# A change to a kernel

A Trainium2 kernel in raw Bass. Each change is traced through the code before it is run; then its result is given, and at the end why.

## The inputs

The reference program's inputs, by name, type and shape:

~~~text
x: float32 [8, 256, 256]
ctx_2048: float32 [8, 77, 512]
mask_BxS2_ik0: int32 [8, 77]
mask_BxS2_if0: int32 [8, 77]
L0_xattn_b: float32 [1]
L0_ffn_gate_w: float32 [256, 8]
L0_ffn_Wg: float32 [8, 256, 704]
L0_ffn_Wu: float32 [8, 256, 704]
L0_ffn_Wd: float32 [8, 704, 256]
L0_ffn_Sg: float32 [256, 352]
L0_ffn_Su: float32 [256, 352]
L0_ffn_Sd: float32 [352, 256]
L1_xattn_W_in: float32 [256, 256]
L1_xattn_b_in: float32 [256]
L1_xattn_g_res: float32 [256]
L1_xattn_g_init: float32 [512]
L1_ffn_gate_w: float32 [32, 256]
L1_ffn_e_bias: float32 [32]
L1_ffn_up_w: float32 [32, 128, 256]
L1_ffn_down_w: float32 [32, 256, 128]
L1_ffn_shared_up_w: float32 [512, 256]
L1_ffn_shared_down_w: float32 [256, 512]
~~~

## The kernel

This version passes the check below. Parts that the changes do not touch are left out, as marked.

~~~python
from contextlib import ExitStack
import numpy as np
# ... lines 3 to 9 stand in the diff
ALU = mybir.AluOpType
ACT = mybir.ActivationFunctionType
AX = mybir.AxisListType
P = 128
B, S, D = 8, 256, 256
NT = B * S // P
NG = NT // 4
KV = 77
NH, DH = 8, 32
E0, I0, IS0 = 8, 704, 352
E1 = 32
# ... lines 21 to 33 stand in the diff
CL = CI + P
CT = CL + 77
CT2 = CT + 77
# ... lines 37 to 47 stand in the diff
    eps = np.float32(0.001)
    dt = -np.log(-np.expm1(-eps), dtype=np.float32)
    a = np.exp(-dt, dtype=np.float32)
    b = np.exp(-eps, dtype=np.float32)
    j = np.arange(KV)
    gap = j[None, :] - j[:, None]
    low = np.where(gap >= 0, np.float64(a) ** np.maximum(gap, 0), 0.0) * np.float64(b)
    c[:KV, CL:CL + KV] = np.where(low < 1e-37, 0.0, low)
    c[:KV, CT:CT + KV] = gap >= 0
    t = np.arange(S)
    for k in range(2):
        c[:, CT2 + k * S:CT2 + (k + 1) * S] = (np.arange(P)[:, None] + k * P) <= t[None, :]
# ... lines 60 to 71 stand in the diff
        self.sem, self.count, self.items, self.met = sem, 0, [], {}
    def __call__(self, fn, *after, sig=True):
        for w in after:
            if w is None:
                continue
            sem, value = w
            if self.met.get(sem.name, 0) < value:
                self.met[sem.name] = value
                self.items.append((None, sem, value))
        self.items.append((fn, self.sem if sig else None, 1))
        if sig:
            self.count += 1
        return (self.sem, self.count)
    def wait(self, w):
        sem, value = w
        if self.met.get(sem.name, 0) < value:
            self.met[sem.name] = value
            self.items.append((None, sem, value))
    def dma(self, fn, sem, value, *after):
        self(fn, *after, sig=False)
        self.items[-1] = (fn, sem, 16)
        return (sem, value)
    def issue(self, eng):
        for fn, sem, value in self.items:
            if fn is None:
                eng.wait_ge(sem, value)
            else:
                ins = fn(eng)
                if sem is not None:
                    ins.then_inc(sem, value)
def build(nc, x, ctxt, mask, plT, b0, gate0, w0, w0s, winT, b_in, g_res, g_init, gate1, e_bias, w1, consts, out):
    xd = x.rearrange("b (s p) d -> p (b s) d", p=P)
    od = out.rearrange("b (s p) d -> p (b s) d", p=P)
# ... lines 105 to 110 stand in the diff
        def sb(name, shape, dt=F32):
            return alloc(st, name, shape, dt)
        def sem(name):
            return st.enter_context(nc.semaphore(name))
        pe, act, dve, pool, sp = (Queue(sem("s_" + n)) for n in ("pe", "act", "dve", "pool", "sp"))
        X = sb("X", [P, NT, D])
        CC = sb("CC", [P, NC_])
        IDB = sb("IDB", [P, P], BF16)
        TRB = sb("TRB", [P, P], BF16)
        ONB = sb("ONB", [P, P], BF16)
        EB = sb("EB", [P, 32])
# ... lines 122 to 129 stand in the diff
        VE = sb("VE", [P, NT])
        RS = sb("RS", [P, NT])
        RT = sb("RT", [P, NT])
        RI = sb("RI", [P, NT], I32)
        RI2 = sb("RI2", [P, NT], I32)
# ... lines 135 to 139 left out
        PR = sb("PR", [P, 4, NT])
        SLOT = sb("SLOT", [P, 2, NT], U32)
        TAB = sb("TAB", [1, NBLK], I32)
        PB = st.enter_context(nc.psum_tensor("PB", [P, 8, 512], F32))
# ... lines 144 to 150 stand in the diff
        s_ga = [sem(f"s_ga{i}") for i in range(4)]
        ident = CC[:, CI:CI + P]
        one = ExitStack()
        WS = sb("WS", [P, WSH])
        WK = sb("WK", [P, 5152])
# ... lines 156 to 169 left out
        XNA = BIG[:, 4, 0:NT * D].rearrange("p (t d) -> p t d", t=NT)
# ... lines 171 to 173 left out
        def load(name, k, dst, src, q=sp, *after):
            return q.dma(lambda e: e.dma_start(dst, src), s_in[name], 16 * k, *after)
        t_x = [sp.dma(lambda e: e.dma_start(X[:, 0:4, :], xd[:, 0:4, :]), s_x[0], 16)] + [None] * (NG - 1)
        t_cc = load("cc", 1, CC[:], consts)
# ... lines 178 to 189 left out
        t_sm = (s_in["sm"], 64)
# ... lines 191 to 199 left out
        def rsqrt_steps(v, y, *after):
            n, m = v.shape[-1], v.shape[0]
            ri, ri2, rt = RI[0:m, 0:n], RI2[0:m, 0:n], RT[0:m, 0:n]
# ... lines 203 to 216 left out
        t_idb = dve(lambda e: e.tensor_copy(IDB[:], ident), t_cc)
        t_trb = dve(lambda e: e.tensor_copy(TRB[:], CC[:, CTR:CTR + P]), t_cc)
        t_onb = pool(lambda e: e.memset(ONB[:], 1.0))
# ... lines 220 to 248 left out
        def first_norm(g):
            for i in range(4 * g, 4 * g + 4):
                dve(lambda e, i=i: e.bn_stats(BNS[:, i % 4, :], X[:, i, :]), t_x[g], *bn[-4:])
            for i in range(4 * g, 4 * g + 4):
                t = dve(lambda e, i=i: e.bn_aggr(MV[:, i, :], BNS[:, i % 4, :]), (dve.sem, dve.count - 3))
# ... lines 254 to 292 left out
            F["sel"] = dve(lambda e: e.tensor_scalar(s, s, float(KV - 1), CC[0:KV, CJ:CJ + 1],
                                                     ALU.min, ALU.is_equal), F["b7"])
# ... lines 295 to 369 left out
            g["mx"] = dve(lambda e: e.tensor_reduce(M8[:], s, AX.X, ALU.max), g["s1"], tk(i - 1, "s2"))
# ... lines 371 to 473 left out
        def bc(ap, n):
            return ap.unsqueeze(len(ap.shape)).broadcast_to([*ap.shape, n])
        def iota(n, m=NT):
            return CC[:, CIO:CIO + n].unsqueeze(1).broadcast_to([P, m, n])
        LG0 = WK[:, 0:128].rearrange("p (t e) -> p t e", t=NT)
        m8 = WK[:, 128:256].rearrange("p (t e) -> p t e", t=NT)
        i8 = WK[:, 256:384].bitcast(U32).rearrange("p (t e) -> p t e", t=NT)
        if_ = WK[:, 384:512].rearrange("p (t e) -> p t e", t=NT)
# ... lines 482 to 493 left out
        def routing():
# ... lines 495 to 506 left out
            t_mm = dve(lambda e: e.tensor_tensor(MM, A1, A2, ALU.add), t1, t2)
# ... lines 508 to 546 left out
            Z["pr"] = dve(lambda e: e.tensor_tensor(PR[:, 1, :], PR[:, 3, :], PR[:, 0, :], ALU.mult), t)
        t_sc = [(s_sc[q], 16 * 8) for q in range(NG)]
        XS = WK[:, 1536:1536 + 768].rearrange("p (a d) -> p a d", a=3)
        SGB = WK[:, 2304:2304 + 704]
        HB = WK[:, 3008:3008 + 1536].rearrange("p (a c) -> p a c", a=2)
        XLATE = WK[:, 4544:5056].rearrange("p (a d) -> p a d", a=2)
# ... lines 553 to 558 left out
        R = [dict() for _ in items]
# ... lines 560 to 607 left out
        def turn_h(n):
            kind, i = items[n]
# ... lines 610 to 621 left out
        def down(n):
            kind, i = items[n]
            if kind == "b":
                def wsl(a, b):
                    return BIG[:, bass.ds(regs[i], 1), a:b].rearrange("p e c -> p (e c)")
                base, nch = 4 * I0, 6
            else:
                def wsl(a, b):
                    return WS[:, a:b]
                base, nch = 4 * IS0, 3
# ... lines 632 to 644 left out
        s_y2 = [sem(f"s_y{i}") for i in range(2)]
# ... lines 646 to 673 left out
                down(n - 1)
            next(steps0, None)
# ... lines 676 to 720 stand in the diff
            return (1, 3)[i % 2] if i < 4 else 2 + i % 2
        def gather(i):
            for k in range(2):
                t = pool.dma(lambda e, k=k: e.indirect_dma_start(
                    out=GY[:, i % 4, k, :], out_offset=None, in_=DY,
# ... lines 726 to 738 stand in the diff
        def combine(g):
            a, b = 4 * g, 4 * g + 4
            for i in range(a, b):
# ... lines 742 to 749 stand in the diff
                if i + 4 < NT:
                    gather(i + 4)
                yield int(i % 2 == 1)
            H3[("cs", g)] = t
        def attend(g):
            a, b = 4 * g, 4 * g + 4
            t = dve(lambda e: e.tensor_scalar(VE[:, a:b], MV[:, a:b, 1], 1.0 + EPS, EPS * EPS, ALU.mult, ALU.add),
                    H3[("cs", g)])
# ... lines 758 to 768 stand in the diff
            def mul(i):
                o, k = PB[:, bank(i), D:2 * D], bank(i)
                for c in range(2):
                    pe(lambda e, c=c: e.matmul(o, XP(i)[:, c, :], WIN[:, c, :], start=(c == 0), stop=False),
                       H3[("x", i)], H3["win"], *BK[k])
# ... lines 774 to 789 left out
        def prep(g):
            a, b = 4 * g, 4 * g + 4
            t = dve(lambda e: e.tensor_scalar(VE[:, a:b], MV[:, a:b, 1], EPS, None, ALU.add), H3["s"])
# ... lines 793 to 818 stand in the diff
            turn(a)
# ... lines 820 to 826 left out
            yield 1
# ... lines 828 to 836 stand in the diff
                return dve(fn, *after)
# ... lines 838 to 912 stand in the diff
                for x in list(live):
                    if next(x, 1):
# ... lines 915 to 922 stand in the diff
            for g in range(NG):
                yield from attend(g)
                yield from prep(g)
                done.add(("s", g))
# ... lines 927 to 934 left out
        def until(what, *gens):
            while what not in done:
                slot(*gens)
        after_steps, route_steps = prepare(), routes()
        for n in range(LB + 2, N + 1):
            k = n - LB - 2
            block_iteration(n)
            if k < 2:
# ... lines 943 to 951 stand in the diff
        last1 = (R[N - 1]["dn"], R[N - 1]["y"])
        for q_ in (act, dve, pool):
            for t in last1:
# ... lines 955 to 1047 stand in the diff
                pe.issue(e)
            @block.vector
            def _(e):
                dve.issue(e)
            @block.scalar
            def _(e):
                act.issue(e)
            @block.gpsimd
            def _(e):
                pool.issue(e)
            @block.sync
            def _(e):
                sp.issue(e)
                e.wait_ge(s_out, 16 * NG)
def rows(a):
    return np.moveaxis(a.reshape(*a.shape[:-2], 2, P, a.shape[-1]), -3, -2).reshape(*a.shape[:-2], P, -1)
def weights_l0(i):
# ... lines 1065 to 1068 left out
    s = np.concatenate([s, np.zeros((3 * P - IS0, D), np.float32)], 0).reshape(3, P, D).transpose(1, 0, 2)
    ws = [rows(np.asarray(i["L0_ffn_Sg"])), rows(np.asarray(i["L0_ffn_Su"])), s.reshape(P, -1)]
    return np.concatenate(w, 2), np.concatenate(ws, 1)
def chunks_l1(i):
# ... lines 1073 to 1080 stand in the diff
    from concourse.bass_utils import run_bass_kernel_spmd as _run
    i = {k: np.asarray(v) for k, v in inputs.items()}
    def split_rows(a):
        return np.ascontiguousarray(a.reshape(2, P, -1).transpose(1, 0, 2))
# ... lines 1085 to 1103 left out
~~~

## The check

Each version is built for the chip and then run in the instruction-level simulator with its race detector on. The run must end, and the outputs must be finite and agree with the reference within bounds. A version can fail by a data race, a semaphore race, a deadlock, NaN or inf, wrong values, a read of memory that it has not written, or a refusal by the build. The simulator fills memory that was never written with NaN and refuses most reads of bytes that still belong to an earlier tile.

## Change 1, to the kernel above

~~~diff
--- before.py
+++ after.py
@@ -3,7 +3,6 @@
 import concourse.bass as bass
 from concourse import mybir
 F32 = mybir.dt.float32
-F32R = mybir.dt.float32r
 BF16 = mybir.dt.bfloat16
 I32 = mybir.dt.int32
 U32 = mybir.dt.uint32
@@ -21,13 +20,16 @@
 NBLK = NT * 2 + E0 - 1
 WE = 4 * I0 + 6 * D
 WSH = 4 * IS0 + 3 * D
-C1 = 36
 SC = 4
-FIRST = 3 * SC
-RING = 4 * SC
+TOPK = 6
+CAP = B * S + P
+RW = 300
+RK, RC, RT6 = D, D + 8, D + 40
+NB1 = (B * S * TOPK + E1 * (P - 1)) // P
+DEAD = E1 * CAP + 1
+LOW = -3.0e38
 EARLY = 12
 LATE = NT - EARLY
-LAG = 2
 EPS = 1e-5
 RSQ_MAGIC = 1597463007.0
 CI = 0
@@ -37,11 +39,12 @@
 CIO = CT2 + 512
 CTC = CIO + NBLK
 CJ = CTC + 2
-CS1 = CJ + 1
-CTR = CS1 + 32
+CTR = CJ + 1
 CIM = CTR + P
 CLO = CIM + 16
-NC_ = CLO + 64
+CT6 = CLO + 64
+CB = CT6 + NT
+NC_ = CB + 32
 def shape_constants():
     c = np.zeros((P, NC_), np.float32)
     c[:, CI:CI + P] = np.eye(P, dtype=np.float32)
@@ -60,12 +63,12 @@
         c[:, CTC + k] = np.arange(P) + k * P
     c[:, CIO:CIO + NBLK] = np.arange(NBLK)
     c[:, CJ] = np.arange(P)
-    for part in range(3):
-        c[part * 32:part * 32 + 32, CS1:CS1 + 32] = np.eye(32)
     c[:, CTR:CTR + P] = np.arange(P)[:, None] < np.arange(P)[None, :]
     c[:, CIM:CIM + 16] = np.arange(16) * P
     e = np.arange(8)
     c[:, CLO:CLO + 64] = (e[None, :] < e[:, None]).reshape(-1)
+    c[:, CT6:CT6 + NT] = (np.arange(NT)[None, :] * P + np.arange(P)[:, None]) * TOPK + P * P
+    c[:, CB:CB + E1] = np.arange(E1) * CAP + 1
     return c
 class Queue:
     def __init__(self, sem):
@@ -105,6 +108,8 @@
     DX = nc.dram_tensor("sorted_x", (NBLK * P, D), F32).ap()
     DY = nc.dram_tensor("sorted_y", (NBLK * P, D), F32).ap()
     DS = nc.dram_tensor("patches", (2, KV + 1, B * D), F32).ap()
+    DX1 = nc.dram_tensor("rows_in", (DEAD + P, RW), F32).ap()
+    DY1 = nc.dram_tensor("rows_out", (P * P + B * S * TOPK, D), F32).ap()
     with ExitStack() as st:
         def alloc(st, name, shape, dt=F32):
             return st.enter_context(nc.sbuf_tensor(name, shape, dt))
@@ -122,8 +127,6 @@
         B0 = sb("B0", [P, 1])
         G0 = sb("G0", [P, 2, 8])
         G1 = sb("G1", [P, 2, 32])
-        G1H = sb("G1H", [P, 2, 32], F32R)
-        G1L = sb("G1L", [P, 2, 32], F32R)
         GR = sb("GR", [P, 2])
         BNS = sb("BNS", [P, 4, 6])
         MV = sb("MV", [P, NT, 2])
@@ -144,7 +147,12 @@
         s_x = [sem(f"s_x{i}") for i in range(NG)]
         s_in = {n: sem("s_in_" + n) for n in ("cc", "b0", "ctx0", "ctx1", "mask", "pl", "sm", "gi", "bin", "win", "ws", "w5", "w4", "dp")}
         s_w = [sem(f"s_w{i}") for i in range(4)]
-        s_st = [sem(f"s_st{i}") for i in range(2)]
+        s_w1 = [sem(f"s_w1{i}") for i in range(5)]
+        s_row = [sem(f"s_row{i}") for i in range(NG)]
+        s_pad = sem("s_pad")
+        s_xb = [sem(f"s_xb{i}") for i in range(12)]
+        s_yb = [sem(f"s_yb{i}") for i in range(8)]
+        s_y6 = [sem(f"s_y6{i}") for i in range(10)]
         s_xs = [sem(f"s_xs{i}") for i in range(3)]
         s_zero, s_spill, s_out = (sem(n) for n in ("s_zero", "s_spill", "s_out"))
         s_sc = [sem(f"s_sc{i}") for i in range(NG)]
@@ -676,45 +684,54 @@
         t_f0 = R[LB]["dn"]
         t_ys = [R[LB]["ys"], R[LB - 1]["ys"]]
         one.close()
-        XH = sb("XH", [P, 2, NT * P], F32R)
-        XL = sb("XL", [P, 2, NT * P], F32R)
-        WH = sb("WH", [P, RING, 512], F32R)
-        WL = sb("WL", [P, RING, 512], F32R)
-        ST = sb("ST", [P, 2, 512])
-        HH = sb("HH", [P, 3, 512], F32R)
-        HL = sb("HL", [P, 3, 512], F32R)
-        DP = sb("DP", [KV + 1, B, D])
-        SELT = sb("SELT", [KV + 1, NT * P])
+        W1E = sb("W1E", [P, E1, 512])
+        W1S = sb("W1S", [P, SC, 512])
+        XTA = sb("XTA", [P, 2, NT * P])
+        XR = sb("XR", [P, NT, RW])
+        R16 = sb("R16", [P, 4096])
         WIN = sb("WIN", [P, 2, D])
         XQ = sb("XQ", [P, 4, D])
         GY = sb("GY", [P, 4, 2, D])
-        XF = sb("XF", [P, 2, 2, P])
         XTW = sb("XTW", [P, 2, 2, P])
+        SC_ = sb("SC_", [P, 2, 4, 32])
+        XTB = sb("XTB", [P, 3, 2, 2, P])
+        MB1 = sb("MB1", [P, 1552])
         for q_ in (act, dve, pool, sp):
             q_.wait(t_f0)
-        SG, HQ, HF = (WK[:, 1024 * k:1024 * k + 1024].rearrange("p (a c) -> p a c", a=2) for k in range(3))
-        CT_ = WK[0:96, 3072:4096].bitcast(BF16)
-        SCW = WK[:, 4096:5120]
-        SEL = WS[0:96, 0:E1 * P // 2].bitcast(BF16)
-        SC_ = sb("SC_", [P, 2, 4, 32])
-        load("dp", 1, DP[:].rearrange("k b d -> k (b d)"), DS[0], sp)
-        load("dp", 2, SELT[:], DS[1], sp)
+        DP = R16[0:KV + 1, 0:B * D].rearrange("k (b d) -> k b d", b=B)
+        SELT = R16[0:KV + 1, 2048:4096]
+        XB = R16[:, 0:12 * RW].rearrange("p (a c) -> p a c", a=12)
+        SG, HF = (WK[:, 1024 * k:1024 * k + 1024].rearrange("p (a c) -> p a c", a=2) for k in range(2))
+        ZT = WK[:, 2048:2048 + RW]
+        HT1 = WK[:, 2348:3116].rearrange("p (a b c) -> p a b c", a=3, b=2)
+        SG1 = WK[:, 3116:3628].rearrange("p (a c) -> p a c", a=2)
+        H1 = WK[:, 3628:4140].rearrange("p (a c) -> p a c", a=2)
+        D2 = WK[:, 3628:3628 + 256].rearrange("p (a c) -> p a c", a=2)
+        SCW = WK[:, 4140:5152]
+        YB = WS[:, 0:2048].rearrange("p (a d) -> p a d", a=8)
+        POS, EBK, WT = (MB1[:, k * P:(k + 1) * P] for k in range(3))
+        DST = MB1[:, 384:512].bitcast(U32)
+        OH = MB1[:, 512:768].rearrange("p (a t e) -> p a t e", a=2, t=4)
+        K8 = MB1[:, 768:832].rearrange("p (a t e) -> p a t e", a=2, t=4)
+        KK = MB1[:, 832:840].rearrange("p (a t) -> p a t", a=2)
+        PT6 = SCW[:, 128:136].rearrange("p (a t) -> p a t", a=2)
+        SLOT1 = MB1[:, 840:968].bitcast(U32).rearrange("p (t k) -> p t k", t=NT)
+        TABR = MB1[0:1, 968:1096].bitcast(I32)
+        TABE = MB1[0:1, 1096:1224].bitcast(I32)
+        TABP = MB1[0:1, 1224:1256].bitcast(I32)
+        ONF = MB1[:, 1256:1384]
+        BASE = MB1[:, 1384:1416]
+        SCAN = MB1[:, 1416:1512].rearrange("p (a c) -> p a c", a=2)
+        NB_1 = MB1[:, 1512:1544]
+        EV = MB1[:, 1544:1552]
+        load("dp", 1, R16[0:KV + 1, 0:2048], DS[0], sp)
+        load("dp", 2, SELT, DS[1], sp)
         t_dp = (s_in["dp"], 32)
         t_win = load("win", 1, WIN[:], winT, sp)
-        t = dve(lambda e: e.tensor_copy(G1H[:], G1[:]), t_sm)
-        t_gates = dve(lambda e: e.tensor_tensor(G1L[:], G1[:], G1H[:].bitcast(F32), ALU.subtract), t)
-        staged, ready, split_done = {}, {}, {}
-        def stage(c):
-            staged[c] = sp.dma(lambda e: e.dma_start(ST[:, c % 2, :], w1[c]), s_st[c % 2], 16 * (c // 2 + 1),
-                               *split_done.get(c - 2, ()))
-        def split(c, *after):
-            th = act(lambda e: e.activation(WH[:, c % RING, :], ST[:, c % 2, :], ACT.Copy), staged[c], *after)
-            tl = pool(lambda e: e.tensor_tensor(WL[:, c % RING, :], ST[:, c % 2, :], WH[:, c % RING, :].bitcast(F32),
-                                                ALU.subtract), th, *after)
-            split_done[c] = (th, tl)
-            ready[c] = tl
-            if c + 2 < C1:
-                stage(c + 2)
+        t_w1s = sp.dma(lambda e: e.dma_start(W1S[:], w1[0:SC].rearrange("c p n -> p c n")), s_w1[4], 16)
+        t_w1e = [sp.dma(lambda e, q=q: e.dma_start(
+            W1E[:, 8 * q:8 * q + 8, :], w1[SC + 8 * q:SC + 8 * q + 8].rearrange("c p n -> p c n")), s_w1[q], 16)
+            for q in range(4)]
         H3 = {}
         BK = {1: (R[LB]["sg"],), 3: (R[LB]["h"],)}
         def bank(i):
@@ -726,13 +743,13 @@
                     in_offset=bass.IndirectOffsetOnAxis(ap=SLOT[:, k, i:i + 1], axis=0)), s_ga[i % 4],
                     16 * (2 * (i // 4) + k + 1), *t_ys, H3.get(("g", i - 4)))
             H3[("y", i)] = t
-        def scaled(i, t):
-            H3[("q", i)] = dve(lambda e: e.tensor_scalar(XQ[:, i % 4, :], X[:, i, :], MV[:, i, 0:1], RS[:, i:i + 1],
+        def scaled(i, t, dst):
+            H3[("q", i)] = dve(lambda e: e.tensor_scalar(dst, X[:, i, :], MV[:, i, 0:1], RS[:, i:i + 1],
                                                          ALU.subtract, ALU.mult), t, H3.get(("tq", i % 4)))
-        def turned(i):
+        def turned(i, src):
             b = bank(i)
             for c in range(2):
-                t = pe(lambda e, c=c: e.transpose(PB[:, b, c * P:(c + 1) * P], XQ[:, i % 4, c * P:(c + 1) * P], ident),
+                t = pe(lambda e, c=c: e.transpose(PB[:, b, c * P:(c + 1) * P], src[:, c * P:(c + 1) * P], ident),
                        H3[("q", i)], *BK.get(b, ()))
             H3[("tq", i % 4)] = t
             return b, t
@@ -742,8 +759,7 @@
                 t = H3[("y", i)]
                 for k in range(2):
                     t = dve(lambda e, i=i, k=k: e.scalar_tensor_tensor(
-                        X[:, i, :], GY[:, i % 4, k, :], PR[:, k, i:i + 1], X[:, i, :], ALU.mult, ALU.add), t,
-                        H3.get("late"))
+                        X[:, i, :], GY[:, i % 4, k, :], PR[:, k, i:i + 1], X[:, i, :], ALU.mult, ALU.add), t)
                     yield 0
                 H3[("g", i)] = t
                 t = stats(i, t)
@@ -758,11 +774,11 @@
             t = yield from rsqrt_steps(VE[:, a:b], RS[:, a:b], t)
             yield 1
             for i in range(a, b):
-                scaled(i, t)
+                scaled(i, t, XQ[:, i % 4, :])
                 yield 0
             yield 1
             def turn(i):
-                k, t = turned(i)
+                k, t = turned(i, XQ[:, i % 4, :])
                 H3[("x", i)] = act(lambda e: e.activation(XP(i).rearrange("p c t -> p (c t)"), PB[:, k, 0:D], ACT.Copy),
                                    t, H3.get(("m", i - 4)))
                 BK[k] = (H3[("x", i)],)
@@ -793,26 +809,19 @@
             t = yield from rsqrt_steps(VE[:, a:b], RS[:, a:b], t)
             yield 1
             for i in range(a, b):
-                scaled(i, t)
+                scaled(i, t, XR[:, i, 0:D])
                 yield 0
             yield 1
             def turn(i):
-                k, t = turned(i)
-                ps = PB[:, k, 0:D].rearrange("p (c t) -> p c t", c=2)
-                tf = act(lambda e: e.activation(XF[:, i % 2, :, :], ps, ACT.Copy), t, H3.get(("lo", i - 2)))
-                th = act(lambda e: e.activation(XH[:, :, i * P:(i + 1) * P], ps, ACT.Copy), t)
-                BK[k] = (tf, th)
-                H3[("lo", i)] = pool(lambda e: e.tensor_tensor(XL[:, :, i * P:(i + 1) * P], XF[:, i % 2, :, :],
-                                                               XH[:, :, i * P:(i + 1) * P].bitcast(F32),
-                                                               ALU.subtract), th)
+                k, t = turned(i, XR[:, i, 0:D])
+                H3[("xt", i)] = act(lambda e: e.activation(XTA[:, :, i * P:(i + 1) * P],
+                                                           PB[:, k, 0:D].rearrange("p (c t) -> p c t", c=2), ACT.Copy), t)
+                BK[k] = (H3[("xt", i)],)
             def rout(i):
-                n, k = 0, bank(i)
+                k = bank(i)
                 for c in range(2):
-                    for x_, w in ((XH, G1H), (XH, G1L), (XL, G1H)):
-                        t = pe(lambda e, x_=x_, w=w, c=c, n=n: e.matmul(
-                            PB[:, k, 256:288], x_[:, c, i * P:(i + 1) * P], w[:, c, :],
-                            start=(n == 0), stop=(n == 5)), H3[("lo", i)], t_gates, *BK[k])
-                        n += 1
+                    t = pe(lambda e, c=c: e.matmul(PB[:, k, 256:288], XTA[:, c, i * P:(i + 1) * P], G1[:, c, :],
+                                                   start=(c == 0), stop=(c == 1)), H3[("xt", i)], t_sm, *BK[k])
                 H3[("r", g)] = act(lambda e: e.activation(SC_[:, g % 2, i % 4, :], PB[:, k, 256:288], ACT.Sigmoid), t,
                                    H3.get(("comb", g - 2)))
                 BK[k] = (H3[("r", g)],)
@@ -828,9 +837,32 @@
             rout(a + 2)
             rout(a + 3)
             yield 1
+        at_ = [0]
+        def room(n, w):
+            a = at_[0]
+            at_[0] += n * w
+            return SCW[:, a:a + n * w].rearrange("p (t e) -> p t e", t=n)
+        scb, rep = room(4, 40), room(4, 40)
+        mx, sm2 = room(4, 16), room(4, 16)
+        gs, gr = room(4, 12), room(4, 12)
+        ga, gb = room(4, 8), room(4, 8)
+        m8r = room(4, 8)
+        smb = room(4, 16).rearrange("p t e -> p (t e)").bitcast(BF16).rearrange("p (t e) -> p t e", t=4)
+        cmb, tt = room(4, 32), room(4, 32)
+        den = room(1, 4).rearrange("p a t -> p (a t)")
+        def route_init():
+            for v in (scb[:, :, 32:40], gs[:, :, 8:12]):
+                t = dve(lambda e, v=v: e.memset(v, LOW))
+            t = dve(lambda e: e.memset(SCAN, 0.0))
+            t = dve(lambda e: e.tensor_copy(BASE, CC[:, CB:CB + E1]), t_cc)
+            t = dve(lambda e: e.memset(XR[:, :, RT6:RW], 0.0))
+            t = dve(lambda e: e.tensor_copy(XR[:, :, RT6], CC[:, CT6:CT6 + NT]), t)
+            H3["ri"] = t
+            t = pool(lambda e: e.memset(ZT, 0.0))
+            H3["ones"] = pool(lambda e: e.memset(ONF, 1.0))
+            sp.dma(lambda e: e.dma_start(DX1[DEAD:DEAD + P, :], ZT), s_pad, 16, t)
         def route(g):
-            def room(at, n):
-                return SCW[:, at:at + n].rearrange("p (t e) -> p t e", t=4)
+            a, b = 4 * g, 4 * g + 4
             count = [0]
             def op(fn, *after):
                 count[0] += 1
@@ -838,75 +870,75 @@
             def pace():
                 return int(count[0] % 5 == 0)
             scr = SC_[:, g % 2, :, :]
-            scb, tmp = room(0, 128), room(128, 128)
-            s4 = SCW[:, 0:128].rearrange("p (g f) -> p g f", f=4)
-            w = [SCW[:, 256 + 32 * k:288 + 32 * k] for k in range(7)]
-            m8, i8, if_ = room(480, 32), SCW[:, 512:544].bitcast(U32).rearrange("p (t e) -> p t e", t=4), room(544, 32)
-            C3 = SCW[:, 576:768].bitcast(BF16).rearrange("p (t a e) -> p t a e", t=4, a=3)
-            den = SCW[:, 768:772]
-            sm = room(784, 128)
-            t = op(lambda e: e.tensor_tensor(scb, scr, EB[:].unsqueeze(1).broadcast_to([P, 4, 32]), ALU.add),
-                   H3[("r", g)], t_sm, H3.get(("c3", g - 1)))
+            s32 = scb[:, :, 0:32]
+            pair = s32.rearrange("p t (q w) -> p t q w", w=2)
+            s4 = s32.rearrange("p t (q f) -> p t q f", f=4)
+            mxp = mx.rearrange("p t (q w) -> p t q w", w=2)
+            smp = sm2.rearrange("p t (q w) -> p t q w", w=2)
+            t = op(lambda e: e.tensor_tensor(s32, scr, EB[:].unsqueeze(1).broadcast_to([P, 4, 32]), ALU.add),
+                   H3[("r", g)], t_sm, H3["ri"])
             yield 0
-            for o, a, b_, f in ((w[0], s4[:, :, 0], s4[:, :, 1], ALU.max), (w[1], s4[:, :, 0], s4[:, :, 1], ALU.min),
-                                (w[2], s4[:, :, 2], s4[:, :, 3], ALU.max), (w[3], s4[:, :, 2], s4[:, :, 3], ALU.min),
-                                (w[4], w[0], w[2], ALU.add), (w[5], w[0], w[1], ALU.add), (w[6], w[2], w[3], ALU.add),
-                                (w[5], w[5], w[6], ALU.max), (w[4], w[4], w[5], ALU.max)):
-                t = op(lambda e, o=o, a=a, b_=b_, f=f: e.tensor_tensor(o, a, b_, f), t)
+            t1 = op(lambda e: e.tensor_tensor(mx, pair[:, :, :, 0], pair[:, :, :, 1], ALU.max), t)
+            t2 = op(lambda e: e.tensor_tensor(sm2, pair[:, :, :, 0], pair[:, :, :, 1], ALU.add), t)
+            yield 0
+            t1 = op(lambda e: e.tensor_tensor(ga, mxp[:, :, :, 0], mxp[:, :, :, 1], ALU.add), t1)
+            t2 = op(lambda e: e.tensor_tensor(gb, smp[:, :, :, 0], smp[:, :, :, 1], ALU.max), t2)
+            yield 0
+            t = op(lambda e: e.tensor_tensor(gs[:, :, 0:8], ga, gb, ALU.max), t1, t2)
+            yield pace()
+            def top(src, dst, k, t):
+                for i in range(4):
+                    t1 = op(lambda e, i=i: e.max(m8r[:, i, :], src[:, i, :]), t)
                 yield pace()
-            gs = w[4].rearrange("p (t e) -> p t e", t=4)
-            def top(src, t):
+                t1 = op(lambda e: e.memset(m8r[:, :, k:8], LOW), t1)
+                yield 0
                 for i in range(4):
-                    t1 = op(lambda e, i=i: e.max(m8[:, i, :], src[:, i, :]), t)
+                    t = op(lambda e, i=i: e.match_replace(dst[:, i, :], m8r[:, i, :], src[:, i, :], LOW), t1)
                 yield pace()
-                for i in range(4):
-                    t = op(lambda e, i=i: e.max_index(i8[:, i, :], m8[:, i, :], src[:, i, :]), t1)
-                yield pace()
-                return op(lambda e: e.tensor_copy(if_, i8), t)
-            def chosen(dst, tmp, n, k, t):
-                t = op(lambda e: e.tensor_tensor(dst, iota(n, 4), bc(if_[:, :, 0], n), ALU.is_equal), t)
-                for j in range(1, k):
-                    t = op(lambda e, j=j: e.tensor_tensor(tmp, iota(n, 4), bc(if_[:, :, j], n), ALU.is_equal), t)
-                    yield pace()
-                    t = op(lambda e: e.tensor_tensor(dst, dst, tmp, ALU.add), t)
-                    yield pace()
                 return t
-            t = yield from top(gs, t)
-            t = yield from chosen(w[0].rearrange("p (t e) -> p t e", t=4), w[1].rearrange("p (t e) -> p t e", t=4), 8, 4, t)
-            t = op(lambda e: e.tensor_tensor(s4, s4, bc(w[0], 4), ALU.mult), t)
+            t = yield from top(gs, gr, 4, t)
+            t = op(lambda e: e.tensor_tensor(ga, gs[:, :, 0:8], gr[:, :, 0:8], ALU.is_gt), t)
+            yield 0
+            t = op(lambda e: e.tensor_tensor(s4, s4, bc(ga, 4), ALU.mult), t)
             yield pace()
-            t = yield from top(scb, t)
-            t = yield from chosen(sm, tmp, 32, 6, t)
-            t = op(lambda e: e.tensor_tensor(scb, sm, scr, ALU.mult), t)
+            t = yield from top(scb, rep, TOPK, t)
+            t = op(lambda e: e.tensor_tensor(smb, s32, rep[:, :, 0:32], ALU.is_gt), t)
+            H3[("sm", g)] = t
+            pe(lambda e: e.matmul(PB[:, 5, 0:128], TRB[:], smb.rearrange("p t e -> p (t e)"), start=True, stop=False,
+                                  skip_group_check=True), t, t_trb, t_onb, H3.get("base"))
+            for i in range(4):
+                t_rk = pe(lambda e, i=i: e.matmul(PB[:, 5, (i + 1) * 32:160], ONB[:],
+                                                  smb[:, i, :].unsqueeze(1).broadcast_to([P, 4 - i, 32]), start=False,
+                                                  stop=(i == 3), skip_group_check=True))
+            yield pace()
+            t = op(lambda e: e.tensor_tensor(cmb, smb, scr, ALU.mult), t)
             H3[("comb", g)] = t
-            yield pace()
-            t = op(lambda e: e.tensor_reduce(den, scb, AX.X, ALU.add), t)
-            yield pace()
+            yield 0
+            t = op(lambda e: e.tensor_reduce(den, cmb, AX.X, ALU.add), t)
+            yield 0
             t = op(lambda e: e.tensor_scalar(den, den, 1e-20, None, ALU.add), t)
             yield pace()
             t = op(lambda e: e.reciprocal(den, den), t)
+            yield 0
+            t_cb = op(lambda e: e.scalar_tensor_tensor(XR[:, a:b, RC:RC + 32], cmb, 2.5, bc(den, 32), ALU.mult,
+                                                       ALU.mult), t)
             yield pace()
-            t = op(lambda e: e.tensor_scalar(den, den, 2.5, None, ALU.mult), t)
-            yield pace()
-            t = op(lambda e: e.tensor_tensor(scb, scb, bc(den, 32), ALU.mult), t)
-            yield pace()
-            t = op(lambda e: e.tensor_copy(C3[:, :, 0, :], scb), t)
-            t = op(lambda e: e.tensor_tensor(tmp, scb, C3[:, :, 0, :], ALU.subtract), t)
-            yield pace()
-            t = op(lambda e: e.tensor_copy(C3[:, :, 1, :], tmp), t)
-            t = op(lambda e: e.tensor_tensor(tmp, tmp, C3[:, :, 1, :], ALU.subtract), t)
-            yield pace()
-            t = op(lambda e: e.tensor_copy(C3[:, :, 2, :], tmp), t)
+            t = op(lambda e: e.tensor_tensor(tt, PB[:, 5, 0:128].rearrange("p (t e) -> p t e", t=4),
+                                             BASE.unsqueeze(1).broadcast_to([P, 4, 32]), ALU.add), t_rk, H3.get("base"))
+            H3["base"] = op(lambda e: e.tensor_tensor(BASE, BASE, PB[:, 5, 128:160], ALU.add), t)
+            yield 0
+            t = op(lambda e: e.tensor_tensor(tt, tt, smb, ALU.mult), t)
+            yield 0
+            for i in range(a, b):
+                t1 = op(lambda e, i=i: e.max(XR[:, i, RK:RK + 8], tt[:, i - a, :]), t)
+            yield 0
+            t = op(lambda e: e.tensor_copy(SLOT1[:, a:b, :], XR[:, a:b, RK:RK + 8]), t1)
+            for i in range(a, b):
+                for j in range(TOPK):
+                    pool.dma(lambda e, i=i, j=j: e.indirect_dma_start(
+                        out=DX1, out_offset=bass.IndirectOffsetOnAxis(ap=SLOT1[:, i, j:j + 1], axis=0),
+                        in_=XR[:, i, :], in_offset=None), s_row[g], 16 * (6 * (i - a) + j + 1), t, t_cb)
             yield 1
-            for i in range(4 * g, 4 * g + 4):
-                k = 2 + i % 2
-                pb = PB[0:96, k, 384:448].bitcast(BF16)
-                t2 = pe(lambda e, i=i, pb=pb: e.transpose(pb, C3[:, i % 4, :, :].rearrange("p a e -> p (a e)"),
-                                                          IDB[:]), t, t_idb, *BK.get(k, ()))
-                t3 = act(lambda e, i=i, pb=pb: e.activation(CT_[:, i * P:(i + 1) * P], pb, ACT.Copy), t2)
-                BK[k] = (t3,)
-            H3[("c3", g)] = t2
-            H3[("ct", g)] = t3
         def slot(*gens):
             live = [x for x in gens if x is not None]
             while live:
@@ -915,8 +947,6 @@
                         live.remove(x)
         for i in range(4):
             gather(i)
-        stage(0)
-        stage(1)
         done = set()
         def prepare():
             yield from combine(0)
@@ -943,9 +973,6 @@
                 H3["win"] = dve(lambda e, k=k: e.tensor_scalar(WIN[:, k, :], WIN[:, k, :], GR[:, k:k + 1], None,
                                                                ALU.mult), t_win, t_sm)
             slot(after_steps)
-            splits = range(k * 2 * SC // LATE, min(2 * SC, (k + 1) * 2 * SC // LATE))
-            for c in splits:
-                split(c)
             down(n - 1)
             slot(after_steps)
         until(("s", 0), after_steps)
@@ -955,93 +982,195 @@
                 q_.wait(t)
         for t in (R[N - 1]["sg"], R[N - 1]["h"], R[N - 1]["hta"], R[N - 1]["xt"], R[N - 1]["y"], *BK[1], *BK[3]):
             pe.wait(t)
-        shared, routed = list(range(SC)), list(range(SC, FIRST))
-        segments = [(0, k, g, shared if k == "s" else routed)
-                    for k, g in (("s", 0), ("s", 1), ("e", 0), ("s", 2), ("e", 1), ("s", 3), ("e", 2), ("e", 3))]
-        for c0 in range(FIRST, C1, SC):
-            segments += [(1 + (c0 - FIRST) // SC, "e", g, list(range(c0, c0 + SC))) for g in range(NG)]
-        order = [(s0, k, g, c, c == cs[0], c == cs[-1]) for s0, k, g, cs in segments for c in cs]
-        N1 = len(order)
-        rec = [dict() for _ in order]
-        drained, chunk_done, ends = [None], {}, {}
+        route_init()
+        units = [(c, g) for g in range(NG) for c in range(SC)]
+        rec = [dict() for _ in units]
+        drained = [None] * NG
         def up1(n):
-            s0, kind, g, c, first, last = order[n]
-            r_, b, q = c % RING, n % 2, rec[n]
-            o = rec[n - 2] if n >= 2 else {}
-            cols = slice(g * 512, g * 512 + 512)
-            i = 0
+            c, g = units[n]
+            b, q, o = n % 2, rec[n], rec[n - 2] if n >= 2 else {}
             for k in range(2):
-                wc = slice(k * P, (k + 1) * P)
-                for w, a in ((WH, XH), (WH, XL), (WL, XH)):
-                    q["up"] = pe(lambda e, w=w, a=a, k=k, wc=wc, i=i: e.matmul(
-                        PB[:, b, :], w[:, r_, wc], a[:, k, cols], start=(i == 0), stop=(i == 5)),
-                        ready[c], H3[("lo", 4 * g + 3)], o.get("sg"))
-                    i += 1
-            if c >= SC:
-                q["bc"] = pe(lambda e: e.matmul(PB[:, 4 + b, :], SEL[:, (c - SC) * P:(c - SC + 1) * P],
-                                                CT_[:, cols], start=True, stop=True), H3["sel"], H3[("ct", g)], o.get("q"))
-        def mid1(n):
-            s0, kind, g, c, first, last = order[n]
+                q["up"] = pe(lambda e, k=k: e.matmul(PB[:, b, :], W1S[:, c, k * P:(k + 1) * P],
+                                                     XTA[:, k, g * 512:g * 512 + 512], start=(k == 0), stop=(k == 1)),
+                             t_w1s, H3[("xt", 4 * g + 3)], o.get("sg"))
+            q["sg"] = act(lambda e: e.activation(SG[:, b, :], PB[:, b, :], ACT.Relu), q["up"], o.get("h"))
+            q["h"] = act(lambda e: e.activation(HF[:, b, :], SG[:, b, :], ACT.Square), q["sg"], o.get("dn"))
+        def down1(n):
+            c, g = units[n]
             b, q = n % 2, rec[n]
-            o = rec[n - 2] if n >= 2 else {}
-            q["sg"] = act(lambda e: e.activation(SG[:, b, :], PB[:, b, :], ACT.Relu),
-                          q["up"], o.get("q"), o.get("h"))
-            if c >= SC:
-                q["q"] = dve(lambda e: e.tensor_tensor(HQ[:, b, :], SG[:, b, :], PB[:, 4 + b, :], ALU.mult),
-                             q["sg"], q["bc"])
-                q["h"] = dve(lambda e: e.tensor_tensor(HF[:, b, :], HQ[:, b, :], SG[:, b, :], ALU.mult),
-                             q["q"], o.get("hh"), o.get("hl"))
-            else:
-                q["h"] = dve(lambda e: e.tensor_tensor(HF[:, b, :], SG[:, b, :], SG[:, b, :], ALU.mult),
-                             q["sg"], o.get("hh"), o.get("hl"))
-        def halve1(n):
-            b, r3, q = n % 2, n % 3, rec[n]
-            o3 = rec[n - 3] if n >= 3 else {}
-            q["hh"] = act(lambda e: e.activation(HH[:, r3, :], HF[:, b, :], ACT.Copy), q["h"], o3.get("dn"))
-            q["hl"] = pool(lambda e: e.tensor_tensor(HL[:, r3, :], HF[:, b, :], HH[:, r3, :].bitcast(F32),
-                                                     ALU.subtract), q["hh"])
-        def down1(n):
-            s0, kind, g, c, first, last = order[n]
-            r3, q, r_ = n % 3, rec[n], c % RING
             for t4 in range(4):
-                for i, (h, w) in enumerate(((HH, WH), (HH, WL), (HL, WH))):
-                    q["dn"] = pe(lambda e, h=h, w=w, i=i, t4=t4: e.matmul(
-                        PB[:, 6 + t4 // 2, (t4 % 2) * D:(t4 % 2 + 1) * D],
-                        h[:, r3, t4 * P:(t4 + 1) * P], w[:, r_, 256:512],
-                        start=(first and i == 0 and t4 % 2 == 0), stop=(last and i == 2),
-                        skip_group_check=True), q["hl"], drained[0] if first else None)
-            chunk_done[c] = q["dn"]
-            if last:
+                q["dn"] = pe(lambda e, t4=t4: e.matmul(
+                    PB[:, 6 + t4 // 2, (t4 % 2) * D:(t4 % 2 + 1) * D],
+                    HF[:, b, t4 * P:(t4 + 1) * P], W1S[:, c, 256:512],
+                    start=(c == 0 and t4 % 2 == 0), stop=(c == SC - 1), skip_group_check=True),
+                    q["h"], drained[g - 1] if g and c == 0 else None)
+            if c == SC - 1:
                 xs = X[:, 4 * g:4 * g + 4, :]
-                drained[0] = ends[g] = dve(lambda e: e.tensor_tensor(
+                drained[g] = dve(lambda e: e.tensor_tensor(
                     xs, PB[:, 6:8, :].rearrange("p a (t d) -> p (a t) d", t=2), xs, ALU.add), q["dn"])
-        todo = list(range(2 * SC, C1))
-        for n in range(N1 + LAG):
-            if n < N1:
-                s0, kind, g, c, first, last = order[n]
-                cc = todo[0] if todo else C1
-                if (cc < FIRST or (cc < min(C1, FIRST + SC * (s0 + 1)) and n % 4 == 1)):
-                    todo.pop(0)
-                    split(cc, chunk_done.get(cc - RING))
-                if s0 == 0 and first:
-                    until((kind, g), after_steps, route_steps)
+        for n in range(len(units) + 1):
+            if n < len(units):
+                if n % SC == 0:
+                    until(("s", units[n][1]), after_steps, route_steps)
                 up1(n)
-                mid1(n)
-                if n < 4:
-                    H3["sel"] = dve(lambda e, a=8 * n: e.tensor_copy(
-                        SEL[:, a * P:(a + 8) * P].rearrange("k (e c) -> k e c", c=P),
-                        bc(CC[0:96, CS1 + a:CS1 + a + 8], P)), t_cc)
-                if s0 == 0:
-                    slot(after_steps)
-            if 1 <= n < N1 + 1:
-                halve1(n - 1)
-            if n >= LAG:
-                down1(n - LAG)
-            if n < N1 and s0 == 0:
-                slot(route_steps, after_steps if n < SC else None)
-        for g in range(NG):
-            sp.dma(lambda e, g=g: e.dma_start(od[:, 4 * g:4 * g + 4, :], X[:, 4 * g:4 * g + 4, :]), s_out,
-                   16 * (g + 1), ends[g])
+                slot(after_steps, route_steps)
+            if n >= 1:
+                down1(n - 1)
+                slot(route_steps)
+        until(("e", NG - 1), route_steps)
+        t = dve(lambda e: e.tensor_copy(TABP, BASE[0:1, :]), H3["base"])
+        for x_ in range(E1):
+            sp(lambda e, x_=x_: pad.__setitem__(x_, e.value_load(TABP[0:1, x_:x_ + 1], min_val=0, max_val=DEAD)),
+               t, sig=False)
+            t_pad = sp.dma(lambda e, x_=x_: e.dma_start(DX1[bass.ds(pad[x_], P), :], ZT), s_pad, 16 * (x_ + 2))
+        pad = {}
+        cmpv = cmb.rearrange("p t e -> p (t e)")
+        PADR = SCW[:, 0:P]
+        wide = WK[:, 3116:3628].rearrange("p (e m) -> p e m", e=E1)
+        t = dve(lambda e: e.tensor_tensor(NB_1, BASE, CC[:, CB:CB + E1], ALU.subtract), H3["base"])
+        t = dve(lambda e: e.tensor_tensor(wide, bc(NB_1, 16), CC[:, CIM:CIM + 16].unsqueeze(1).broadcast_to([P, E1, 16]),
+                                          ALU.is_gt), t)
+        t = dve(lambda e: e.tensor_reduce(NB_1, wide, AX.X, ALU.add), t)
+        t = dve(lambda e: e.tensor_copy(SCAN[:, 0, 16:48], NB_1), t)
+        for k in range(5):
+            s_, d_ = k % 2, (k + 1) % 2
+            t = dve(lambda e, s_=s_, d_=d_, k=k: e.tensor_tensor(
+                SCAN[:, d_, 16:48], SCAN[:, s_, 16:48], SCAN[:, s_, 16 - (1 << k):48 - (1 << k)], ALU.add), t)
+        le = cmpv[:, 0:32]
+        t_le = dve(lambda e: e.tensor_scalar(le, SCAN[:, 1, 16:48], CC[:, CJ:CJ + 1], None, ALU.is_le), t)
+        t1 = dve(lambda e: e.tensor_reduce(EV[:, 0:1], le, AX.X, ALU.add), t_le)
+        t = dve(lambda e: e.tensor_tensor(cmpv[:, 32:64], le, NB_1, ALU.mult), t_le)
+        t = dve(lambda e: e.tensor_reduce(EV[:, 1:2], cmpv[:, 32:64], AX.X, ALU.add), t)
+        t = dve(lambda e: e.tensor_tensor(EV[:, 2:3], CC[:, CJ:CJ + 1], EV[:, 1:2], ALU.subtract), t)
+        t = dve(lambda e: e.tensor_scalar(EV[:, 2:3], EV[:, 2:3], float(P), 1.0, ALU.mult, ALU.add), t)
+        t = dve(lambda e: e.scalar_tensor_tensor(EV[:, 2:3], EV[:, 0:1], float(CAP), EV[:, 2:3], ALU.mult, ALU.add),
+                t, t1)
+        t = dve(lambda e: e.tensor_scalar(EV[:, 2:3], EV[:, 2:3], float(DEAD), None, ALU.min), t)
+        t1 = dve(lambda e: e.tensor_scalar(EV[:, 0:1], EV[:, 0:1], float(E1 - 1), None, ALU.min), t)
+        for k in range(4):
+            dve(lambda e, k=k: e.tensor_scalar(PADR[:, 32 * k:32 * k + 32], CC[:, CIO:CIO + 32], float(P),
+                                               CC[:, CJ:CJ + 1], ALU.mult, ALU.add), H3["base"])
+        for k in range(1, 4):
+            dve(lambda e, k=k: e.tensor_scalar(PADR[:, 32 * k:32 * k + 32], PADR[:, 32 * k:32 * k + 32],
+                                               float(32 * k * P), None, ALU.add), (dve.sem, dve.count))
+        t = dve(lambda e: e.tensor_scalar(D2[:, 0, :], ident, EV[:, 2:3], None, ALU.mult), t)
+        t = dve(lambda e: e.tensor_scalar(D2[:, 1, :], ident, EV[:, 0:1], None, ALU.mult), t1)
+        t = pe(lambda e: e.matmul(PB[:, 4, 0:256], ONF, D2.rearrange("p a c -> p (a c)"), start=True, stop=True), t,
+               H3["ones"])
+        t_tab = dve(lambda e: e.tensor_copy(TABR, PB[0:1, 4, 0:128]), t)
+        t_tabe = dve(lambda e: e.tensor_copy(TABE, PB[0:1, 4, 128:256]), t)
+        dve(lambda e: e.tensor_scalar(POS, PB[:, 4, 0:128], CC[:, CJ:CJ + 1], None, ALU.add), t)
+        t_meta = dve(lambda e: e.tensor_copy(EBK, PB[:, 4, 128:256]), t)
+        NPR = P // 2
+        G = [dict() for _ in range(NPR)]
+        MQ, XL_, YT = {}, {}, {}
+        row_of, exp_of = {}, {}
+        def pr(s, what):
+            return G[s].get(what) if 0 <= s < NPR else None
+        def fetch1(s):
+            for b in (2 * s, 2 * s + 1):
+                sp(lambda e, b=b: row_of.__setitem__(b, e.value_load(TABR[0:1, b:b + 1], min_val=0, max_val=DEAD)),
+                   t_tab, sig=False)
+                XL_[b] = sp.dma(lambda e, b=b: e.dma_start(XB[:, b % 12, :], DX1[bass.ds(row_of[b], P), :]),
+                                s_xb[b % 12], 16 * (b // 12 + 1), t_pad, H3[("m", NT - 1)],
+                                *[(s_row[g], 16 * 24) for g in range(NG)], pr(s - 6, "T"), MQ.get((s - 6) // 2))
+        def turn1(s):
+            for j in range(2):
+                for k in range(2):
+                    G[s]["T"] = pe(lambda e, j=j, k=k: e.transpose(
+                        PB[:, s % 2, (2 * j + k) * P:(2 * j + k + 1) * P], XB[:, (2 * s + j) % 12, k * P:(k + 1) * P],
+                        ident), XL_[2 * s + j], pr(s - 2, "xt"), rec[-2 + s % 2]["sg"])
+            G[s]["xt"] = act(lambda e: e.activation(XTB[:, s % 3, :, :, :].rearrange("p a k t -> p (a k t)"),
+                                                    PB[:, s % 2, :], ACT.Copy), G[s]["T"], pr(s - 3, "U"))
+        def meta1(q):
+            a, m = 4 * q, q % 2
+            xb = XB[:, a % 12:a % 12 + 4, :]
+            ready = [XL_[b] for b in range(a, a + 4)]
+            t = dve(lambda e: e.tensor_tensor(K8[:, m, :, :], xb[:, :, RK:RK + 8], bc(POS[:, a:a + 4], 8), ALU.is_gt),
+                    t_meta, *ready)
+            t2 = dve(lambda e: e.tensor_tensor(OH[:, m, :, :], iota(32, 4), bc(EBK[:, a:a + 4], 32), ALU.is_equal))
+            t = dve(lambda e: e.tensor_reduce(KK[:, m, :], K8[:, m, :, :], AX.X, ALU.add), t)
+            t2 = dve(lambda e: e.tensor_tensor(OH[:, m, :, :], OH[:, m, :, :], xb[:, :, RC:RC + 32], ALU.mult), t2)
+            t1 = dve(lambda e: e.tensor_tensor(PT6[:, m, :], xb[:, :, RT6], PADR[:, a:a + 4], ALU.max))
+            t = dve(lambda e: e.tensor_tensor(DST[:, a:a + 4], PT6[:, m, :], KK[:, m, :], ALU.add), t, t1)
+            MQ[q] = dve(lambda e: e.tensor_reduce(WT[:, a:a + 4], OH[:, m, :, :], AX.X, ALU.add), t2)
+        def w1e(b, lo, hi):
+            return W1E[:, bass.ds(exp_of[b], 1), lo:hi].rearrange("p e c -> p (e c)")
+        def up2(s):
+            for j in range(2):
+                b = 2 * s + j
+                pe(lambda e, b=b: exp_of.__setitem__(b, e.value_load(TABE[0:1, b:b + 1], min_val=0, max_val=E1 - 1)),
+                   t_tabe, *(t_w1e if s == 0 else ()), sig=False)
+                for k in range(2):
+                    G[s]["U"] = pe(lambda e, b=b, j=j, k=k: e.matmul(
+                        PB[:, 4 + s % 2, j * P:(j + 1) * P], XTB[:, s % 3, j, k, :], w1e(b, k * P, (k + 1) * P),
+                        start=(k == 0), stop=(k == 1)), G[s]["xt"], pr(s - 2, "sg"), H3["base"], t_meta)
+            G[s]["sg"] = act(lambda e: e.activation(SG1[:, s % 2, :], PB[:, 4 + s % 2, 0:256], ACT.Relu), G[s]["U"],
+                             pr(s - 2, "h"), t_meta)
+        def mid2(s):
+            for j in range(2):
+                b = 2 * s + j
+                G[s]["h"] = dve(lambda e, b=b, j=j: e.scalar_tensor_tensor(
+                    H1[:, s % 2, j * P:(j + 1) * P], SG1[:, s % 2, j * P:(j + 1) * P], WT[:, b:b + 1],
+                    SG1[:, s % 2, j * P:(j + 1) * P], ALU.mult, ALU.mult), G[s]["sg"], pr(s - 2, "HT"), MQ[s // 2])
+        def turnh(s):
+            for j in range(2):
+                G[s]["HT"] = pe(lambda e, j=j: e.transpose(PB[:, 6 + s % 2, j * P:(j + 1) * P],
+                                                           H1[:, s % 2, j * P:(j + 1) * P], ident),
+                                G[s]["h"], pr(s - 2, "ht"), drained[NG - 1])
+            G[s]["ht"] = dve(lambda e: e.tensor_copy(HT1[:, s % 3, :, :].rearrange("p b c -> p (b c)"),
+                                                     PB[:, 6 + s % 2, 0:256]), G[s]["HT"], pr(s - 3, "D"))
+        def down2(s):
+            for j in range(2):
+                b = 2 * s + j
+                G[s]["D"] = pe(lambda e, b=b, j=j: e.matmul(PB[:, 2 + s % 2, j * D:(j + 1) * D], HT1[:, s % 3, j, :],
+                                                            w1e(b, 256, 512), start=True, stop=True),
+                               G[s]["ht"], pr(s - 2, "y"), *BK[2], *BK[3])
+            b = 2 * s
+            G[s]["y"] = act(lambda e, b=b: e.activation(YB[:, b % 8:b % 8 + 2, :].rearrange("p a d -> p (a d)"),
+                                                   PB[:, 2 + s % 2, :], ACT.Copy), G[s]["D"], YT.get(b - 8),
+                            YT.get(b - 7))
+            for b in (2 * s, 2 * s + 1):
+                YT[b] = pool.dma(lambda e, b=b: e.indirect_dma_start(
+                    out=DY1, out_offset=bass.IndirectOffsetOnAxis(ap=DST[:, b:b + 1], axis=0),
+                    in_=YB[:, b % 8, :], in_offset=None), s_yb[b % 8], 16 * (b // 8 + 1), G[s]["y"], MQ[s // 2])
+        for s in range(6):
+            fetch1(s)
+        for s in range(-1, NPR + 3):
+            if 0 <= s - 3:
+                down2(s - 3)
+            if s + 1 < NPR:
+                turn1(s + 1)
+                if (s + 1) % 2 == 0:
+                    meta1((s + 1) // 2)
+                if s + 7 < NPR:
+                    fetch1(s + 7)
+            if 0 <= s < NPR:
+                up2(s)
+            if 0 <= s - 1 < NPR:
+                mid2(s - 1)
+                turnh(s - 1)
+        Y6 = W1E[:].rearrange("p e c -> p (e c)")[:, 0:10 * TOPK * D].rearrange("p (a c) -> p a c", a=10)
+        y6d = DY1[P * P:P * P + B * S * TOPK, :].rearrange("(t p k) d -> t p (k d)", p=P, k=TOPK)
+        SUM = H1[:].rearrange("p a (b c) -> p (a b) c", b=1)
+        sums, adds = {}, {}
+        def fetch6(i):
+            sums[("l", i)] = sp.dma(lambda e: e.dma_start(Y6[:, i % 10, :], y6d[i]), s_y6[i % 10], 16 * (i // 10 + 1),
+                                    G[NPR - 1]["D"], sums.get(i - 10), *[YT[P - 8 + k] for k in range(8)])
+        for i in range(NT):
+            if i < 10:
+                fetch6(i)
+        for i in range(NT):
+            sums[i] = dve(lambda e, i=i: e.tensor_reduce(
+                SUM[:, i % 2, :], Y6[:, i % 10, :].rearrange("p (k d) -> p d k", k=TOPK), AX.X, ALU.add),
+                sums[("l", i)], adds.get(i - 2), G[NPR - 1]["HT"])
+            adds[i] = dve(lambda e, i=i: e.tensor_tensor(X[:, i, :], X[:, i, :], SUM[:, i % 2, :], ALU.add), sums[i])
+            if i + 10 < NT:
+                fetch6(i + 10)
+            if i % 4 == 3:
+                g = i // 4
+                sp.dma(lambda e, g=g: e.dma_start(od[:, 4 * g:4 * g + 4, :], X[:, 4 * g:4 * g + 4, :]), s_out,
+                       16 * (g + 1), adds[i])
         with nc.Block() as block:
             @block.tensor
             def _(e):
@@ -1073,8 +1202,8 @@
     u = np.concatenate([np.asarray(i["L1_ffn_shared_up_w"]), np.asarray(i["L1_ffn_up_w"]).reshape(E1 * P, D)], 0)
     d = np.concatenate([np.asarray(i["L1_ffn_shared_down_w"]).T,
                         np.asarray(i["L1_ffn_down_w"]).transpose(0, 2, 1).reshape(E1 * P, D)], 0)
-    u = u.T.reshape(2, P, C1, P).transpose(2, 1, 0, 3).reshape(C1, P, 2 * P)
-    return np.ascontiguousarray(np.concatenate([u, d.reshape(C1, P, D)], 2))
+    u = u.T.reshape(2, P, SC + E1, P).transpose(2, 1, 0, 3).reshape(SC + E1, P, 2 * P)
+    return np.ascontiguousarray(np.concatenate([u, d.reshape(SC + E1, P, D)], 2))
 def kernel(**inputs):
     import concourse.bacc as _bacc
     from concourse import mybir as _mybir
~~~

### Trace

1. Hunks in order.
- Constants: F32R, C1, FIRST, RING and LAG go. TOPK, CAP=2176, RW=300, DEAD=69633 and LOW arrive. CC drops CS1 and gains CT6 and CB.
- DRAM: DX1 (DEAD+128 rows of 300) and DY1 (16384+12288 rows).
- Semaphores: s_w1, s_row, s_pad, s_xb, s_yb and s_y6 replace s_st.
- SBUF: W1E, W1S, XTA, XR, R16, XTB and MB1 replace the split weights. Views of WK, WS, R16 and MB1 are redrawn.
- combine loses `H3.get("late")`. scaled/turned take a buffer. prep writes XR and XTA, and rout is plain fp32.
- route is rewritten: top-6, ranks in PSUM bank 5, and a scatter to DX1.
- The dense expert loop becomes a shared pass (banks 0, 1, 6, 7), a block table (bank 4), 128 dynamic blocks (banks 0-7) and a gather of DY1.

2. Space. New late buffers: 65536+8192+16384+19200+16384+2048+4096+8192+2048+1024+6144+6208 = 155456 bytes. The old ones: 150528. Less 512 for G1H/G1L and plus 64 for CC, growth is about 4.5 KB. Printed persistent buffers (X 16384, CC 4368, WS 8704, WK 20608, small ones near 2.3 KB) bring the total near 207.8 KB against about 212992 usable bytes. Some allocations are left out, so the total cannot be closed; a few small ones would fit.

3. Views. SCW is WK 4140:5152, 1012 columns. The rooms take 160+160+64+64+48+48+32+32+32+64+128+128+4 = 964. HT1 is 2348:3116, SG1 to 3628, H1 to 4140. MB1 ends at 1552. YB's 2048 fit WS's 2176. XB's 3600 fit R16. All fit.

4. Does early writing of WK hit layer 0? `route_init()` follows the waits of act, dve and pool on last1, and PE waits on the last readers. SP touches ZT only after the pool memset. W1E is loaded after `q_.wait(t_f0)` on sp, as DP was; the exact layout of the released buffers is left out.

5. Is the lost `"late"` wait needed? Its setter is not printed. The printed last1 wait puts R[N-1]["y"] ahead of later DVE work. Tiles 12-15 are combined in the last group, with attend and prep of three groups before it. No printed line shows an exposed access.

6. Route. Counting ops: s32 1, pairs 3, groups 5, gs 6, top-4 15, mask 17, top-6 26, smb 27. m8r's tail is set to LOW, and match_replace then meets LOW only in pad columns 32:40 (8:12 for gs), preset in route_init and waited by `H3["ri"]`. So exactly six entries drop, and `is_gt` gives six ones. The group mask zeroes the scores outside the chosen groups, as the zero masking in the old code also did.

7. Rank PSUM. The TRB matmul with start=True clears bank 5's bits and writes 0:128. ONB with i=0 covers 32:160 with start=False, so 128:160 is overwritten and the others add. The PSUM page of the Trainium skill states this behaviour for clear bits. DVE reads wait t_rk, and the next group's first matmul waits `H3.get("base")`. smb's rewrite in the next group follows tt, which waited t_rk. Each DVE op has only one PSUM input.

8. Is SC_ rewritten too early if `H3.get(("comb", g - 2))` is None? `route(0)` sets comb at op 28, after two truthy paces (counts 10 and 15), thus in its third slot. It advances beside after_steps from the first shared unit. rout(2) needs a remaining group's attend and prep plus another attend, many more slots. The key exists by then.

9. DX1 contents. tt is base+rank, from 1, or 0; max gives six keys and two zeros. XR columns: 0:256 by scaled, 256:264 keys, 264:296 weights, 296 CT6, 297:300 zero. Every scattered column is written. Scatter waits t and t_cb; 24 DMAs bring s_row[g] to 384, the value fetched against.

10. Padding: does it race with scatters in flight? Pad x starts at x*2176+1+count and runs 128 rows; count ≤ 2048, so it ends by the next expert's base. Rows are disjoint. s_pad: 16 for DEAD, then 16*(x_+2), ending at 528, and only the full value is waited. `pad = {}` follows the loop textually, but the lambdas run at issue. The simulator's handling of indirect destinations is not printed; layer 0 scatters likewise.

11. Table. NB_1 = sum(count > 128k) = ceil(count/128), up to 16 with CIM's 16 columns. Five scan steps 1..16 read columns down to 0, zeroed by the memset, ending in SCAN[:,1]. At most floor((12288+32*127)/128)=127 blocks. A spare block has EV0=32, giving at least 32*2176+1=69633, clipped to DEAD; the expert is clipped to 31 after that read. D2 is read by PE before H1's first write, because U waits t_meta. wide lies in SG1, also held by t_meta.

12. DST. A real row gives 16384+6*token+KK, with KK its position among descending keys, 0..5. A pad row has zero keys and RT6=0, so it lands at b*128+p < 16384. Each DMA has distinct rows, as the DMA page of the Trainium skill requires of indirect scatters. PADR has its own waits, and t_meta comes later on DVE.

13. Pipeline. s=-1: turn1(0), meta1(0), fetch1(6), which waits T(0) and MQ[0]. s=0: turn1(1), fetch1(7) with MQ[0]. s=20: down2(17), turn1(21), fetch1(27) with MQ[10], made at s=19. XB slot reuse holds: 12 slots, six pairs. XTB %3 waits U(s-3). HT1 %3 waits D(s-3): turnh(19) at s=20 needs D(16), traced at s=19. s=66: down2(63).
s_xb slot 0 sees 16,32,..; s_yb ends at 256; YB waits YT[b-8] and YT[b-7].
All waits name items traced earlier, so FIFO queues cannot cycle.

14. Banks. 0/1: rec[-2 + s%2]["sg"], units 14 and 15, matching parity. 2/3: `*BK[2], *BK[3]`. 4/5: H3["base"] and t_meta. 6/7: drained[NG-1]. Two start=True matmuls share a bank in up2 and down2, but each group finishes before the next clears bits, and data stays.

15. R16: does XB overwrite DP/SELT early? fetch1 waits H3[("m", NT-1)] and all s_row, which follow the last group's routing, hence its attention result. Closed.

16. Tail. Y6 takes 15360 of W1E's 16384 columns; fetch6 waits the last D and YT[120..127], one per s_yb, so all DY1 rows have landed. y6d order (t p k) equals CT6's token*6+k. SUM over H1 waits the last HT. X's adds follow drained on DVE. s_out reaches 64.

17. Shared pass. HF waits dn of n-2, traced at n-1; SG waits h of n-2. Bank 6/7 group start clears only at c==0, t4 even; the odd half overwrites clear columns. Relu then Square equals the old product.

18. No fault found. The riskiest access is the row fetch from DX1 at dynamic offsets, closed by t_pad at 528 and the four s_row waits at 384. Remaining doubt lies in the SBUF total, unseen uses of removed names, and how the detector records indirect writes. The forecast is a pass.

Verdict before the run: it passes the check (chance of passing: 71 in 100).

### Result

The version passed the check. It also gave the right result on a Trainium2 chip.

## Why change 1 passed

A near version failed with a data race:

~~~text
RaceCondition: Single-core race (core 0)
WRITE(rows_out) without proper synchronization with prior op WRITE(rows_out) that updates s_yb3 to 32, but this WRITE only waited on s_yb3 >= 16. Both are SDMA packets (numbered per (queue, engine) ring, over the whole run, in the order their producers registered them): prior is packet #171 on SWDGE queue 0 (qPoolDynamic) engine 7; current is packet #174 on SWDGE queue 0 (qPoolDynamic) engine 7: same ring (engine 7), but no packet from #171 up to (not including) #174 carries DMB or WB, and a bit on the later packet itself orders nothing before it. Remedy: DMB or WB on the earlier packet (or on [cut]
[cut]
~~~

From that version to this one (the hunks that bear on the fault; 2 others are left out):

~~~diff
--- before.py
+++ after.py
@@ -68,5 +68,5 @@
     e = np.arange(8)
     c[:, CLO:CLO + 64] = (e[None, :] < e[:, None]).reshape(-1)
-    c[:, CT6:CT6 + NT] = (np.arange(NT)[None, :] * P + np.arange(P)[:, None]) * TOPK + P
+    c[:, CT6:CT6 + NT] = (np.arange(NT)[None, :] * P + np.arange(P)[:, None]) * TOPK + P * P
     c[:, CB:CB + E1] = np.arange(E1) * CAP + 1
     return c
@@ -110,5 +110,5 @@
     DS = nc.dram_tensor("patches", (2, KV + 1, B * D), F32).ap()
     DX1 = nc.dram_tensor("rows_in", (DEAD + P, RW), F32).ap()
-    DY1 = nc.dram_tensor("rows_out", (P + B * S * TOPK, D), F32).ap()
+    DY1 = nc.dram_tensor("rows_out", (P * P + B * S * TOPK, D), F32).ap()
     with ExitStack() as st:
         def alloc(st, name, shape, dt=F32):
@@ -1025,5 +1026,5 @@
         pad = {}
         cmpv = cmb.rearrange("p t e -> p (t e)")
-        over = tt
+        PADR = SCW[:, 0:P]
         wide = WK[:, 3116:3628].rearrange("p (e m) -> p e m", e=E1)
         t = dve(lambda e: e.tensor_tensor(NB_1, BASE, CC[:, CB:CB + E1], ALU.subtract), H3["base"])
@@ -1047,4 +1048,10 @@
         t = dve(lambda e: e.tensor_scalar(EV[:, 2:3], EV[:, 2:3], float(DEAD), None, ALU.min), t)
         t1 = dve(lambda e: e.tensor_scalar(EV[:, 0:1], EV[:, 0:1], float(E1 - 1), None, ALU.min), t)
+        for k in range(4):
+            dve(lambda e, k=k: e.tensor_scalar(PADR[:, 32 * k:32 * k + 32], CC[:, CIO:CIO + 32], float(P),
+                                               CC[:, CJ:CJ + 1], ALU.mult, ALU.add), H3["base"])
+        for k in range(1, 4):
+            dve(lambda e, k=k: e.tensor_scalar(PADR[:, 32 * k:32 * k + 32], PADR[:, 32 * k:32 * k + 32],
+                                               float(32 * k * P), None, ALU.add), (dve.sem, dve.count))
         t = dve(lambda e: e.tensor_scalar(D2[:, 0, :], ident, EV[:, 2:3], None, ALU.mult), t)
         t = dve(lambda e: e.tensor_scalar(D2[:, 1, :], ident, EV[:, 0:1], None, ALU.mult), t1)
@@ -1085,6 +1092,6 @@
             t = dve(lambda e: e.tensor_reduce(KK[:, m, :], K8[:, m, :, :], AX.X, ALU.add), t)
             t2 = dve(lambda e: e.tensor_tensor(OH[:, m, :, :], OH[:, m, :, :], xb[:, :, RC:RC + 32], ALU.mult), t2)
-            t = dve(lambda e: e.scalar_tensor_tensor(DST[:, a:a + 4], xb[:, :, RT6], CC[:, CJ:CJ + 1], KK[:, m, :],
-                                                     ALU.max, ALU.add), t)
+            t1 = dve(lambda e: e.tensor_tensor(PT6[:, m, :], xb[:, :, RT6], PADR[:, a:a + 4], ALU.max))
+            t = dve(lambda e: e.tensor_tensor(DST[:, a:a + 4], PT6[:, m, :], KK[:, m, :], ALU.add), t, t1)
             MQ[q] = dve(lambda e: e.tensor_reduce(WT[:, a:a + 4], OH[:, m, :, :], AX.X, ALU.add), t2)
         def w1e(b, lo, hi):
~~~

The place most easily broken is the second indirect scatter, `out=DY1` indexed by `DST[:, b:b + 1]`. Scatters of nearby blocks are not ordered against each other: each waits only `G[s]["y"]` and `MQ[s // 2]`, and semaphore waits cover only reuse of a `YB` slot. They are safe only if no two such blocks name the same row.

Real rows are distinct: `CT6` gives P*P + 6*token and `KK` adds 0 to 5. Padding rows have `RT6` 0 and no positive keys, so their row comes from the max alone. Here that is `PADR[:, a:a + 4]`, built as 128*b + p from four pieces of 32 columns, so block b owns rows 128b to 128b+127, below P*P = 16384, where the real rows begin.

In the near version the max took `CC[:, CJ:CJ + 1]`, which is p alone, and DY1 had only P spare rows. Every block's padding in partition p then went to row p. The message reports this as WRITE(rows_out) against an earlier WRITE(rows_out) on qPoolDynamic, with s_yb3 at 32 expected and only 16 waited. The deciding rule, from the message and the DMA page, is that two DMAs on one ring that write the same row are not ordered without a completion wait.

The trace in hindsight. The forecast was right. Step 12 decided it, giving padding row b*128+p below 16384, though it argued distinct rows only within one DMA and left unsaid that blocks must also be disjoint.



The result settles step 2's open SBUF total, step 10's doubt about indirect destinations and step 18's removed names. Steps 4, 5 and 15 rested partly on left-out lines; step 8 estimated slots rather than counting them.

To carry over. When blocks scatter to one DRAM tensor through indices and no wait orders the DMAs, check that destination rows, padding rows included, differ between blocks as well as within each DMA.
